# A change to a kernel

A Trainium2 kernel in raw Bass. Each change is traced through the code before it is run; then its result is given, and at the end why.

## The inputs

From the reference program:

~~~python
kernel_name = 'mk_recurrent_d1_jaxref_r8_0afde5'
~~~

The reference program's inputs, by name, type and shape:

~~~text
L0_attn_x: float32 [32, 256, 128]
L0_attn_ln1_w: float32 [128]
L0_attn_ln1_b: float32 [128]
L0_attn_ln2_w: float32 [128]
L0_attn_ln2_b: float32 [128]
L0_attn_time_decay: float32 [128]
L0_attn_time_first: float32 [128]
L0_attn_tmk: float32 [128]
L0_attn_tmv: float32 [128]
L0_attn_tmr: float32 [128]
L0_attn_att_kw: float32 [128, 128]
L0_attn_att_vw: float32 [128, 128]
L0_attn_att_rw: float32 [128, 128]
L0_attn_att_ow: float32 [128, 128]
L0_attn_f_tmk: float32 [128]
L0_attn_f_tmr: float32 [128]
L0_attn_f_kw: float32 [512, 128]
L0_attn_f_rw: float32 [128, 128]
L0_attn_f_vw: float32 [128, 512]
L0_ffn_gate_w: float32 [8, 128]
L0_ffn_shared_gate: float32 [256, 128]
L0_ffn_shared_up: float32 [256, 128]
L0_ffn_shared_down: float32 [128, 256]
L0_ffn_r_gate: float32 [8, 256, 128]
L0_ffn_r_up: float32 [8, 256, 128]
L0_ffn_r_down: float32 [8, 128, 256]
~~~

## The kernel

This version passes the check below. Parts that the changes do not touch are left out, as marked.

~~~python
import concourse.bass as bass
from concourse import mybir
from contextlib import ExitStack
BATCH, SEQ, CH = 32, 256, 128
TOKENS = BATCH * SEQ
P = 128
CHUNK = 512
BPC = CHUNK // SEQ
TPC = CHUNK // P
CHUNKS = TOKENS // CHUNK
TILES = TOKENS // P
FFN = 512
FQ = FFN // P
EXPERTS = 8
EF = 256
EQ = EF // P
GROUP = 4
GT = GROUP * TPC
XTILES = TILES + EXPERTS - 1
XROW = CH + 4
EXW = 2 * EF + EQ * CH
NOWHERE = 1 << 20
EPS = 1e-5
NEG = -1e38
NXS, NEW, NXH, NHX, AHEAD = 12, 5, 8, 3, 4
(V_G1, V_B1, V_G2, V_B2, V_DECAY, V_FIRST, V_TMK, V_TMV, V_TMR, V_FTMK, V_FTMR, V_W) = range(12)
NVEC = 11
K_ID, K_TRI, K_ONE, K_E8, K_CAP, K_TILE, K_TOK = 0, 128, 256, 384, 392, 456, 536
NCST = K_TOK + TILES
EARLY, LATE = 14, 16
E_STEP = 6
def plan():
    steps = [[[] for _ in range(8)] for _ in range(CHUNKS + 2)]
    shared = [("S", m, q) for m in range(EARLY) for q in range(2)] + [("D", EARLY - 1, 0)]
    for k in range(8):
        steps[0][k].append(shared.pop(0))
    for i in range(1, E_STEP):
        for k in (0, 2, 4, 6):
            steps[i][k].append(shared.pop(0))
    steps[E_STEP][0] += shared
    slots = [("E", n) for n in range(-2, XTILES + 2)]
    steps[E_STEP][0] += slots[:2]
    slots = slots[2:]
    width = 9
    for n, slot in enumerate(slots):
        place = n * 8 * width // len(slots)
        steps[E_STEP + place // 8][place % 8].append(slot)
    late = [("S", m, q) for m in range(EARLY, LATE) for q in range(2)] + [("D", LATE - 1, 0)]
    for k, item in zip((0, 1, 2, 3, 4), late):
        steps[CHUNKS][k].append(item)
    for c in range(6):
        steps[CHUNKS - 1][c + 2].append(("Z", c))
    for c in range(6, CHUNKS - 3):
        steps[CHUNKS][c - 6].append(("Z", c))
    for c in range(CHUNKS - 3, CHUNKS + 1):
        steps[CHUNKS + 1][0].append(("Z", c))
    return steps
PLAN = plan()
def program(nc, x, vecs, cst, att_w, f_kw, f_vw, gate_w, sh_up, sh_dn, ex_w, out):
    f32, i32 = mybir.dt.float32, mybir.dt.int32
    ALU, ACT, AX = mybir.AluOpType, mybir.ActivationFunctionType, mybir.AxisListType
    xs_dram = nc.dram_tensor("tokens_by_expert", [XTILES * P, XROW], f32, kind="Internal").ap()
    routed_dram = nc.dram_tensor("routed_out", [TOKENS, CH], f32, kind="Internal").ap()
    ctx = ExitStack()
    with ctx:
        def sb(name, width, dt=f32):
            return ctx.enter_context(nc.sbuf_tensor(name, [P, width], dt))
        def sem(name):
            return ctx.enter_context(nc.semaphore(name))
        def bank(name):
            return ctx.enter_context(nc.psum_tensor(name, [P, CHUNK], f32))
        XN = sb("xn", TILES * XROW)
        XT = sb("xt", TOKENS)
        VEC = sb("vectors", 12)
        CST = sb("consts", NCST)
        ATT = sb("att", 5 * CH)
        FKW = sb("fkw", FFN)
        FVW = sb("fvw", FQ * CH)
        GW = sb("gw", EXPERTS)
        SUP = sb("sup", 2 * EF)
        SDN = sb("sdn", EQ * CH)
        PAD = sb("pad_row", XROW)
        R2 = sb("r2", TILES)
        POS = sb("pos", TILES, i32)
        ET = sb("expert_of_tile", 80, i32)
        NH = sb("minus_half", TILES)
        XI = [sb(f"xi{u}", CHUNK) for u in range(4)]
        BS = [sb(f"bs{u}", TPC * 6) for u in range(2)]
        MV = sb("mv", TILES * 2)
        NM, VE, RS, NB, V2 = (sb(n, TILES) for n in ("nm", "ve", "rs", "nb", "v2"))
        MX, POSF = sb("mx", TILES), sb("posf", TILES)
        RT = sb("rt", 8 * EXPERTS)
        Z1, D1 = sb("z1", CHUNK), sb("d1", CHUNK)
        H1 = sb("h1", BPC * (SEQ + 1))
        XK, XV, XR = sb("xk", CHUNK), sb("xv", CHUNK), sb("xr", CHUNK)
        PP, E1, E2, EV = (sb(n, BPC * (SEQ + 1)) for n in ("pp", "e1", "e2", "ev"))
        BA = sb("bb_aa", 2 * BPC * (SEQ + 1))
        BB, AA = (BA[:, k * BPC * (SEQ + 1):(k + 1) * BPC * (SEQ + 1)] for k in range(2))
        DN, TV = sb("den_num", 2 * CHUNK), sb("tanh_d_and_value", 2 * CHUNK)
        (DEN, NUM), (TT, N2) = ((t[:, 0:CHUNK], t[:, CHUNK:2 * CHUNK]) for t in (DN, TV))
        DD, LQ = sb("dd", CHUNK), sb("lq", CHUNK)
        TR, RW = sb("tr", CHUNK), sb("rw", CHUNK)
# ... lines 103 to 106 left out
        TF, UU = sb("tf", CHUNK), D2
        RK = sb("rk", 2 * CHUNK)
        KK = sb("kk", FQ * CHUNK)
        CAND, OH, CUM = (KK[:, k * TILES * EXPERTS:(k + 1) * TILES * EXPERTS] for k in range(3))
        TG = [sb(f"tg{q}", CHUNK) for q in range(EQ)]
        HS = [sb(f"hs{u}", EQ * CHUNK) for u in range(2)]
        XS = [sb(f"xs{u}", XROW) for u in range(NXS)]
        EW = [sb(f"ew{u}", EXW) for u in range(NEW)]
        XH = [sb(f"xh{u}", P + CH) for u in range(NXH)]
        PX = [sb(f"px{u}", EF) for u in range(2)]
        HX = [sb(f"hx{u}", EF) for u in range(NHX)]
        RR = [EW[u][:, 0:CHUNK] for u in range(4)]
        BK, BV = bank("bank_k"), bank("bank_v")
        FA, FB = bank("bank_fa"), bank("bank_fb")
        FBA = (FB, FA)
        BO = bank("bank_out")
        RING = [bank(f"bank_ring{u}") for u in range(3)]
        GU, BX = RING[0:2], RING[2]
        s_w = sem("vectors_constants_router_loaded")
        s_wa = sem("attention_and_shared_weights_loaded")
        s_fill = sem("xs_dram_filled")
        s_pad = sem("pad_row_made")
        s_init = sem("constants_made")
        s_tok = sem("token_numbers_written")
# ... lines 131 to 135 left out
        s_xn, s_xnt, s_xt = sem("xn_made"), sem("xn_transposed"), sem("xt_made")
# ... lines 137 to 153 left out
                                               sem("kk_even"), sem("kk_odd"))
        s_kv, s_u, s_s = sem("kv"), sem("u"), sem("s")
        s_sg, s_tg, s_su, s_hs = sem("sh_gate"), sem("sh_silu"), sem("sh_up"), sem("sh_h")
        s_sd, s_sh = sem("sh_down"), sem("sh_out")
        s_xs = [sem(f"xs_loaded{u}") for u in range(NXS)]
        s_ew = [sem(f"expert_weights_loaded{u}") for u in range(NEW)]
        s_xsc, s_bx, s_xh = sem("xs_scaled"), sem("x_transposed_and_down"), sem("xh_copied")
        s_gu, s_px, s_hx, s_dn = sem("gate_up"), sem("x_gated"), sem("x_h"), sem("x_down")
        s_yo = [sem(f"y_scattered{u}") for u in range(NXH)]
        s_fx = [sem(f"final_x_loaded{u}") for u in range(4)]
        s_fr_in = [sem(f"final_routed_loaded{u}") for u in range(4)]
        s_fy, s_fw, s_fv, s_fo = sem("final_y"), sem("final_silu"), sem("final_gated"), sem("final_out")
        s_out = [sem(f"out_stored{u}") for u in range(4)]
        ident = CST[:, K_ID:K_ID + P]
        def vec(n):
            return VEC[:, n:n + 1]
        def tiles(ap):
            return ap.rearrange("p (j c) -> p j c", j=TPC)
        def batches(ap):
            return ap.rearrange("p (b t) -> p b t", b=BPC)
        def now(t):
            return t[:, :].rearrange("p (b t) -> p b t", b=BPC)[:, :, 1:SEQ + 1]
        def before(t):
            return t[:, :].rearrange("p (b t) -> p b t", b=BPC)[:, :, 0:SEQ]
        def per_tile(ap):
            return ap.unsqueeze(2).to_broadcast([P, TPC, CH])
        def part(t, c, w):
            return t[:, c * w:(c + 1) * w]
        rows_of_xn = XN[:, :].rearrange("p (n c) -> p n c", c=XROW)
        def xn(c):
            return rows_of_xn[:, c * TPC:(c + 1) * TPC, 0:CH]
        def xn_tile(t):
            return XN[:, t * XROW:t * XROW + CH]
        def stats(t, a, b):
            v = t[:, 2 * a:2 * b].rearrange("p (j s) -> p s j", s=2)
            return v[:, 0, :], v[:, 1, :]
        def rows(dram, c):
            return dram[c * CHUNK:(c + 1) * CHUNK, :].rearrange("(j p) c -> p j c", p=P)
        RT_CHOSEN = 4 * (CHUNKS // GROUP)
        RT_COUNTED = RT_CHOSEN + EXPERTS + 1
        RT_PLACED = RT_COUNTED + 12
        RT_DONE = RT_PLACED + 2
        def sent(n):
            return sum(1 for m in range(2, n) if m % NXH == n % NXH)
        def ring(k):
            return RING[k % 3]
        def transposed(eng, t):
            if t < 4:
                eng.wait_ge(s_bx, t + 1)
            else:
                eng.wait_ge(s_dn, t - 3)
        block = ctx.enter_context(nc.Block())
        def settle(eng):
            eng.sem_inc(s_settled, 1)
        @block.sync
        def _(sp):
            def load_x(c):
                if c >= 4:
                    sp.wait_ge(s_xn, c - 3)
                sp.dma_start(tiles(XI[c % 4][:, :]), rows(x, c)).then_inc(s_xi[c % 4], 16)
            for c in range(4):
                load_x(c)
            for c in range(4, CHUNKS):
                load_x(c)
                if c == CHUNKS - 1:
                    sp.wait_ge(s_pad, 2)
                    sp.dma_start(xs_dram.rearrange("(n p) c -> p n c", p=P),
                                 PAD[:, :].unsqueeze(1).to_broadcast([P, XTILES, XROW])).then_inc(s_fill, 16)
            def load_rows(n):
                if n >= NXS:
                    m = n - NXS + 2
                    sp.wait_ge(s_yo[m % NXH], 16 * (sent(m) + 1))
                sp.dma_start(XS[n % NXS][:, :], xs_dram[n * P:(n + 1) * P, :]).then_inc(s_xs[n % NXS], 16)
            def load_weights(n):
                if n >= NEW:
                    sp.wait_ge(s_dn, n - NEW + 1)
                e = nc.sync.value_load(ET[0:1, n:n + 1], min_val=0, max_val=EXPERTS - 1)
                sp.dma_start(EW[n % NEW][:, :], ex_w[bass.ds(e * P, P), :]).then_inc(s_ew[n % NEW], 16)
            sp.wait_ge(s_rt, RT_DONE)
            for n in range(NEW):
                load_weights(n)
            for c in range(CHUNKS):
                sp.wait_ge(s_sct[c], 16 * TPC)
            for n in range(NEW + AHEAD):
                load_rows(n)
            for n in range(NEW, XTILES):
                load_weights(n)
                if n + AHEAD < XTILES:
                    load_rows(n + AHEAD)
            def load_final_x(c):
                if c >= 4:
                    sp.wait_ge(s_fo, c - 3)
                else:
                    sp.wait_ge(s_xn, CHUNKS)
                sp.dma_start(tiles(XI[c % 4][:, :]), rows(x, c)).then_inc(s_fx[c % 4], 16)
            def load_final_routed(c):
                if c >= 4:
                    sp.wait_ge(s_fy, c - 3)
                sp.dma_start(tiles(RR[c % 4]), rows(routed_dram, c)).then_inc(s_fr_in[c % 4], 16)
            def store(c):
                sp.wait_ge(s_fo, c + 1)
                sp.dma_start(rows(out, c), xn(c)).then_inc(s_out[c % 4], 16)
            for c in range(4):
                load_final_x(c)
            for u in range(NXH):
                sp.wait_ge(s_yo[u], 16 * sum(1 for m in range(2, XTILES + 2) if m % NXH == u))
            for c in range(4):
                load_final_routed(c)
            for c in range(CHUNKS):
                if c + 4 < CHUNKS:
                    load_final_routed(c + 4)
                if c > 0:
                    store(c - 1)
                    if c + 3 < CHUNKS:
                        load_final_x(c + 3)
            store(CHUNKS - 1)
            for u in range(4):
                sp.wait_ge(s_out[u], 16 * (CHUNKS // 4))
        @block.tensor
        def _(pe):
            def first_transpose(c):
                pe.wait_ge(s_xn, c + 1)
                if c >= 2:
                    pe.wait_ge(s_xt, c - 1)
                b = (BO, BV)[c % 2]
                for j in range(TPC):
                    last = nc.tensor.transpose(part(b, j, P), xn_tile(c * TPC + j), ident)
                last.then_inc(s_xnt, 1)
# ... lines 282 to 291 left out
            def routing_prefix():
                pe.wait_ge(s_rt, RT_COUNTED)
                nc.tensor.matmul(FB[:, 0:EXPERTS], CST[:, K_TRI:K_TRI + P], RT[:, 0:EXPERTS], start=True, stop=True)
                nc.tensor.matmul(FB[:, EXPERTS:2 * EXPERTS], CST[:, K_ONE:K_ONE + P], RT[:, 0:EXPERTS],
                                 start=True, stop=True).then_inc(s_rm, 1)
            def z1_transpose(c):
                pe.wait_ge(s_z1, c + 1)
                if c > 0:
                    pe.wait_ge(s_d, c)
                for j in range(TPC):
                    last = nc.tensor.transpose(part(BK, j, P), part(Z1, j, P), ident)
                last.then_inc(s_z1t, 1)
# ... lines 304 to 330 left out
            def z2_transpose(c):
                pe.wait_ge(s_z2, TPC * c + TPC)
                for j in range(TPC):
                    last = nc.tensor.transpose(part(FB, j, P), part(Z2, j, P), ident)
                last.then_inc(s_z2t, 1)
            def ffn_receptance(c):
                pe.wait_ge(s_mix2, 2 * c + 1)
                for j in range(TPC):
                    last = nc.tensor.matmul(part(FB, j, CH), part(XR2, j, P), part(ATT, 4, CH), start=True, stop=True)
                last.then_inc(s_fr, 1)
# ... lines 341 to 367 left out
            def shared_part(m, q):
                if q == 0:
                    if m == EARLY:
                        pe.wait_ge(s_hx, XTILES)
                        pe.wait_ge(s_xh, XTILES + 4)
                    if m > 1:
                        pe.wait_ge(s_sh, m - 1)
                    elif m == 0:
                        pe.wait_ge(s_xt, 1)
                else:
                    pe.wait_ge(s_tg, 2 * m + 1)
                nc.tensor.matmul(ring(5 * m + 3 * q)[:, :], part(SUP, q, P), part(XT, m, CHUNK), start=True, stop=True)\
                  .then_inc(s_sg, 1)
                if q == 1:
                    pe.wait_ge(s_hs, 2 * m + 1)
                elif m > 0:
                    pe.wait_ge(s_tg, 2 * m)
                nc.tensor.matmul(ring(5 * m + 3 * q + 1)[:, :], part(SUP, EQ + q, P), part(XT, m, CHUNK),
                                 start=True, stop=True).then_inc(s_su, 1)
                if q == 0 and m not in (0, EARLY):
                    shared_down(m - 1)
            def expert_slot(n):
                if n == -2:
                    pe.wait_ge(s_hs, 2 * EARLY)
                    pe.wait_ge(s_sh, EARLY)
                if 0 <= n < XTILES:
                    pe.wait_ge(s_xh, n + 1)
                    pe.wait_ge(s_ew[n % NEW], 16 * (n // NEW + 1))
                    if n >= 2:
                        pe.wait_ge(s_hx, n - 1)
                    w, xt = EW[n % NEW], XH[(n - 2) % NXH]
                    for q in range(2 * EQ):
                        last = nc.tensor.matmul(part(GU[n % 2], q, P), part(w, q, P), xt[:, 0:P],
                                                start=True, stop=True)
                    last.then_inc(s_gu, 1)
                if n > -2:
                    pe.wait_ge(s_xh, n + 2)
                if n + 2 < XTILES:
                    pe.wait_ge(s_xsc, n + 3)
                    last = nc.tensor.transpose(BX[:, 0:P], XS[(n + 2) % NXS][:, 0:CH], ident)
                    if n < 2:
                        last.then_inc(s_bx, 1)
                if n >= 2:
                    pe.wait_ge(s_hx, n - 1)
                    w, h = EW[(n - 2) % NEW], HX[(n - 2) % NHX]
                    for q in range(EQ):
                        last = nc.tensor.matmul(BX[:, P:P + CH], part(h, q, P), part(w, 2 * EQ + q, CH),
                                                start=(q == 0), stop=(q == EQ - 1))
                    last.then_inc(s_dn, 1)
            def fill(i, k):
                for kind, n, q in [(item + (0,))[:3] for item in PLAN[i][k]]:
                    if kind == "S":
                        shared_part(n, q)
                    elif kind == "D":
                        shared_down(n)
                    elif kind == "E":
                        expert_slot(n)
# ... lines 425 to 471 left out
        def _(act):
            for dst, src, s in ((VEC[:, 0:NVEC], vecs, s_w), (CST[:, :], cst, s_w), (GW[:, :], gate_w, s_w),
                                (ATT[:, :], att_w, s_wa), (SUP[:, :], sh_up, s_wa), (SDN[:, :], sh_dn, s_wa),
                                (FKW[:, :], f_kw, s_wa), (FVW[:, :], f_vw, s_wa)):
                act.dma_start(dst, src).then_inc(s, 16)
            def first_xn(c):
                act.wait_ge(s_nb, c + 1)
                for j in range(TPC):
                    t = c * TPC + j
                    last = nc.scalar.activation(xn_tile(t), part(XI[c % 4], j, P), ACT.Identity,
                                                bias=NB[:, t:t + 1], scale=RS[:, t:t + 1])
                last.then_inc(s_xn, 1)
            def first_xt(c):
                act.wait_ge(s_xnt, c + 1)
                nc.scalar.activation(part(XT, c, CHUNK), (BO, BV)[c % 2][:, :], ACT.Copy).then_inc(s_xt, 1)
            def second_rstd(a, b, n):
                act.wait_ge(s_v2, 3 * n + 3)
                nc.scalar.activation(R2[:, a:b], V2[:, a:b], ACT.Ln).then_inc(s_r2, 1)
                act.wait_ge(s_r2, 2 * n + 1)
                nc.scalar.activation(R2[:, a:b], R2[:, a:b], ACT.Exp, scale=-0.5).then_inc(s_r2, 1)
            def scores():
                act.wait_ge(s_rt, RT_CHOSEN - 3)
                act.wait_ge(s_tok, 1)
                nc.scalar.activation(rows_of_xn[:, :, CH + 1], MX[:, :], ACT.Sigmoid).then_inc(s_sc, 1)
            def make_h1(c):
                act.wait_ge(s_z1t, c + 1)
                if c > 0:
                    act.wait_ge(s_mix, 3 * c)
                nc.scalar.activation(now(H1), batches(BK[:, :]), ACT.Identity, bias=vec(V_B1), scale=vec(V_G1))\
                  .then_inc(s_h1, 1)
            def decays(c):
                act.wait_ge(s_b, c + 1)
                nc.scalar.activation(now(E2), now(E2), ACT.Exp).then_inc(s_e2, 1)
                act.wait_ge(s_a, c + 1)
                nc.scalar.activation(now(E1), now(E1), ACT.Exp).then_inc(s_e1, 1)
            def tanh_d(c):
                act.wait_ge(s_d, c + 1)
                if c > 0:
                    act.wait_ge(s_num, c)
                nc.scalar.activation(TT, DD[:, :], ACT.Tanh, scale=0.5).then_inc(s_tt, 1)
            def receptance(c):
                act.wait_ge(s_r, c + 1)
                if c > 0:
                    act.wait_ge(s_tn, c)
                nc.scalar.activation(TR[:, :], FA[:, :], ACT.Tanh, scale=0.5).then_inc(s_tr, 1)
            def inverse_of_den(c):
                act.wait_ge(s_num, c + 1)
                if c > 0:
                    act.wait_ge(s_rw, c)
                nc.scalar.activation(LQ[:, :], DEN, ACT.Ln, bias=CST[:, K_ONE:K_ONE + 1]).then_inc(s_lq, 1)
                act.wait_ge(s_lq, c + 1)
                nc.scalar.activation(LQ[:, :], LQ[:, :], ACT.Exp, scale=-1.0).then_inc(s_iq, 1)
# ... lines 524 to 531 left out
            def make_h2(c):
                act.wait_ge(s_z2t, c + 1)
                if c > 0:
                    act.wait_ge(s_mix2, 2 * c)
                nc.scalar.activation(now(H2), batches(FB[:, :]), ACT.Identity, bias=vec(V_B2), scale=vec(V_G2))\
                  .then_inc(s_h2, 1)
            def ffn_tanh(c):
                act.wait_ge(s_fr, c + 1)
                if c > 0:
                    act.wait_ge(s_u, c)
                nc.scalar.activation(TF[:, :], FB[:, :], ACT.Tanh, scale=0.5).then_inc(s_tf, 1)
            def ffn_relu(c, q):
                act.wait_ge(s_fk, 4 * c + q + 1)
                if c > 0 or q >= 2:
                    act.wait_ge((s_kk, s_kd)[q % 2], 2 * c + q // 2)
                nc.scalar.activation(part(RK, q % 2, CHUNK), (FA, FB)[q % 2][:, :], ACT.Relu).then_inc(s_rk, 1)
            def ffn_square(c, q):
                act.wait_ge(s_rk, 4 * c + q + 1)
                if q == 0 and c > 0:
                    act.wait_ge(s_kv, c)
                elif q == 0:
                    act.wait_ge(s_rt, RT_DONE)
                nc.scalar.activation(part(KK, q, CHUNK), part(RK, q % 2, CHUNK), ACT.Square).then_inc(s_kk, 1)
            def shared_out(m):
                act.wait_ge(s_sd, m + 1)
                nc.scalar.activation(part(XT, m, CHUNK), ring(5 * (m + 1) + 2)[:, :], ACT.Copy).then_inc(s_sh, 1)
            def shared_part(m, q):
                act.wait_ge(s_sg, 2 * m + q + 1)
                if m > 0:
                    act.wait_ge(s_hs, 2 * m + q - 1)
                nc.scalar.activation(TG[q][:, :], ring(5 * m + 3 * q)[:, :], ACT.Silu).then_inc(s_tg, 1)
                if q == 0 and m not in (0, EARLY):
                    shared_out(m - 1)
            def scale_rows(n):
                act.wait_ge(s_xs[n % NXS], 16 * (n // NXS + 1))
                xs = XS[n % NXS]
                nc.scalar.activation(xs[:, 0:CH], xs[:, 0:CH], ACT.Identity, scale=xs[:, CH + 1:CH + 2])\
                  .then_inc(s_xsc, 1)
            def expert_slot(n):
                if n == -2:
                    for t in range(3):
                        scale_rows(t)
                a = 0 if n + 2 < XTILES else P
                b = P + CH if n >= 2 else P
                transposed(act, n + 2)
                if n >= 2:
                    act.wait_ge(s_gu, n - 1)
                if n >= 2 + NXH:
                    act.wait_ge(s_yo[n % NXH], 16 * sent(n))
                nc.scalar.activation(XH[n % NXH][:, a:b], BX[:, a:b], ACT.Copy).then_inc(s_xh, 1)
                if 0 <= n < XTILES:
                    act.wait_ge(s_gu, n + 1)
                    nc.scalar.activation(PX[n % 2][:, :], GU[n % 2][:, 0:EF], ACT.Silu).then_inc(s_px, 1)
                if 3 <= n + 4 < XTILES:
                    scale_rows(n + 4)
            def final_part(c):
                if c < CHUNKS:
                    act.wait_ge(s_fy, c + 1)
                    nc.scalar.activation(part(XT, c, CHUNK), part(XT, c, CHUNK), ACT.Silu).then_inc(s_fw, 1)
            def fill(i, k):
                for kind, n, q in [(item + (0,))[:3] for item in PLAN[i][k]]:
                    if kind == "S":
                        shared_part(n, q)
                    elif kind == "D":
                        shared_out(n)
                    elif kind == "E":
                        expert_slot(n)
                    elif kind == "Z":
                        final_part(n)
            def step(i):
                C, T, P1 = 0 < i <= CHUNKS, i < CHUNKS, i + 1 < CHUNKS
# ... lines 603 to 641 left out
            for c in range(CHUNKS):
# ... lines 643 to 645 left out
                if c == 5:
                    second_rstd(0, GT, 0)
                    act.wait_ge(s_wa, 16 * 5)
                    nc.scalar.activation(part(ATT, 3, CH), part(ATT, 3, CH), ACT.Copy, scale=0.5).then_inc(s_half, 1)
                if c == 10:
                    act.wait_ge(s_init, 3)
                    make_h1(0)
            first_xt(CHUNKS - 1)
            second_rstd(GT, TILES, 1)
            decays(0)
            scores()
            nc.scalar.preload_act_table_set("silu_and_others")
            for i in range(CHUNKS + 2):
                step(i)
        @block.gpsimd
        def _(pool):
            nc.gpsimd.memset(PAD[:, :], 0.0).then_inc(s_pad, 1)
            pool.wait_ge(s_pad, 1)
            nc.gpsimd.memset(PAD[:, CH:CH + 1].bitcast(i32), NOWHERE).then_inc(s_pad, 1)
            nc.gpsimd.memset(NH[:, :], -0.5).then_inc(s_init, 1)
            nc.gpsimd.memset(PP[:, :], NEG).then_inc(s_init, 1)
            for t in (H1, H2, E1, E2, EV, BA):
                last = nc.gpsimd.memset(t[:, :], 0.0)
            last.then_inc(s_init, 1)
            nc.gpsimd.memset(rows_of_xn[:, :, CH:XROW], 0.0).then_inc(s_init, 1)
            pool.wait_ge(s_init, 4)
            def token_numbers():
                pool.wait_ge(s_w, 16 * 3)
                nc.gpsimd.tensor_copy(rows_of_xn[:, :, CH].bitcast(i32), CST[:, K_TOK:K_TOK + TILES]).then_inc(s_tok, 1)
            def first(c):
                a, b = c * TPC, (c + 1) * TPC
                mean, var = stats(MV, a, b)
                pool.wait_ge(s_mv, TPC * (c + 1))
                settle(pool)
                nc.gpsimd.tensor_scalar(VE[:, a:b], var, EPS, None, ALU.add).then_inc(s_ve, 1)
                nc.gpsimd.tensor_scalar(NM[:, a:b], mean, -1.0, None, ALU.mult).then_inc(s_nm, 1)
                pool.wait_ge(s_ve, c + 1)
                nc.gpsimd.tensor_tensor(RS[:, a:b], VE[:, a:b], NH[:, 0:TPC], ALU.pow).then_inc(s_rs, 1)
                pool.wait_ge(s_nm, c + 1)
                pool.wait_ge(s_rs, c + 1)
                nc.gpsimd.tensor_tensor(NB[:, a:b], NM[:, a:b], RS[:, a:b], ALU.mult).then_inc(s_nb, 1)
            def second_variance(a, b, n):
                mean, var = stats(MV, a, b)
                nc.gpsimd.tensor_tensor(V2[:, a:b], RS[:, a:b], var, ALU.mult).then_inc(s_v2, 1)
                pool.wait_ge(s_v2, 3 * n + 1)
                nc.gpsimd.tensor_tensor(V2[:, a:b], V2[:, a:b], RS[:, a:b], ALU.mult).then_inc(s_v2, 1)
                pool.wait_ge(s_v2, 3 * n + 2)
                nc.gpsimd.tensor_scalar(V2[:, a:b], V2[:, a:b], EPS, None, ALU.add).then_inc(s_v2, 1)
            def make_d1(c):
                pool.wait_ge(s_h1, c + 1)
                if c > 0:
                    pool.wait_ge(s_mix, 3 * c)
                nc.gpsimd.tensor_tensor(batches(D1[:, :]), now(H1), before(H1), ALU.subtract).then_inc(s_d1, 1)
            def rstd_of_x2(c):
                mean, var = stats(MV2, 0, TPC)
                pool.wait_ge(s_mv2, TPC * (c + 1))
                if c > 0:
                    pool.wait_ge(s_z2, TPC * c)
                settle(pool)
                nc.gpsimd.tensor_scalar(SM2[:, 0:TPC], var, EPS, None, ALU.add).then_inc(s_sm2, 1)
                nc.gpsimd.tensor_scalar(SM2[:, 2 * TPC:3 * TPC], mean, -1.0, None, ALU.mult).then_inc(s_nm2, 1)
                pool.wait_ge(s_sm2, c + 1)
                nc.gpsimd.tensor_tensor(SM2[:, TPC:2 * TPC], SM2[:, 0:TPC], NH[:, 0:TPC], ALU.pow).then_inc(s_rs2, 1)
                pool.wait_ge(s_nm2, c + 1)
                pool.wait_ge(s_rs2, c + 1)
                nc.gpsimd.tensor_tensor(SM2[:, 2 * TPC:3 * TPC], SM2[:, 2 * TPC:3 * TPC], SM2[:, TPC:2 * TPC],
                                        ALU.mult).then_inc(s_nb2, 1)
            def make_rw(c):
                pool.wait_ge(s_tn, c + 1)
                pool.wait_ge(s_iq, c + 1)
                if c > 0:
                    pool.wait_ge(s_att, c)
                nc.gpsimd.tensor_tensor(RW[:, :], NUM, LQ[:, :], ALU.mult).then_inc(s_rw, 1)
            def scatter_rows(t):
                settle(pool)
                nc.gpsimd.indirect_dma_start(
                    xs_dram, bass.IndirectOffsetOnAxis(ap=POS[:, t:t + 1], axis=0),
                    XN[:, t * XROW:(t + 1) * XROW], None).then_inc(s_sct[t // TPC], 16)
            def expert_slot(n):
                if n >= 2:
                    pool.wait_ge(s_xh, n + 3)
                    settle(pool)
                    nc.gpsimd.indirect_dma_start(
                        routed_dram, bass.IndirectOffsetOnAxis(ap=XS[(n - 2) % NXS][:, CH:CH + 1].bitcast(i32), axis=0),
                        XH[n % NXH][:, P:P + CH], None,
                        bounds_check=TOKENS - 1, oob_is_err=False).then_inc(s_yo[n % NXH], 16)
            def fill(i, k):
                for kind, n, q in [(item + (0,))[:3] for item in PLAN[i][k]]:
                    if kind == "E":
                        expert_slot(n)
            sending = iter(range(TILES))
            def scatter(count):
                for _, t in zip(range(count), sending):
                    scatter_rows(t)
            def step(i):
                C, T, P1 = 0 < i <= CHUNKS, i < CHUNKS, i + 1 < CHUNKS
                if C:
                    rstd_of_x2(i - 1)
                if P1:
                    make_d1(i + 1)
                for k in range(4):
                    fill(i, k)
                if 0 < i < E_STEP:
                    scatter(12)
                for k in range(4, 8):
                    fill(i, k)
                if i == 0:
                    pool.wait_ge(s_fill, 16)
                    pool.wait_ge(s_rt, RT_PLACED)
                    pool.wait_ge(s_sc, 1)
                    pool.wait_ge(s_tok, 1)
                    scatter(4)
                if T:
                    make_rw(i)
            token_numbers()
            for c in range(CHUNKS):
                first(c)
                if c == 3:
                    second_variance(0, GT, 0)
            second_variance(GT, TILES, 1)
            make_d1(0)
            for i in range(CHUNKS + 2):
                step(i)
        @block.vector
        def _(dve):
            def first_stats(c):
                dve.wait_ge(s_xi[c % 4], 16 * (c // 4 + 1))
                if c > 1:
                    dve.wait_ge(s_mv, TPC * (c - 1))
                for j in range(TPC):
                    nc.vector.bn_stats(part(BS[c % 2], j, 6), part(XI[c % 4], j, P)).then_inc(s_bn, 1)
            def first_aggregate(c):
                dve.wait_ge(s_bn, TPC * c + TPC)
                settle(dve)
                for j in range(TPC):
                    nc.vector.bn_aggr(part(MV, c * TPC + j, 2), part(BS[c % 2], j, 6)).then_inc(s_mv, 1)
            done = [0]
            def link(ins):
                done[0] += 1
                ins.then_inc(s_rt, 1)
                dve.wait_ge(s_rt, done[0])
            E, J = EXPERTS, TILES
# ... lines 788 to 805 left out
            def routing_counts():
                dve.wait_ge(s_oh, CHUNKS // GROUP)
                for e in range(E):
                    link(nc.vector.tensor_tensor_scan(cum[:, e, :], CST[:, K_ONE:K_ONE + J], oh[:, e, :], 0.0,
                                                      ALU.mult, ALU.add))
                link(nc.vector.tensor_copy(tot, cum[:, :, J - 1]))
# ... lines 812 to 822 left out
            def routing_rows():
# ... lines 824 to 827 left out
                X = 72
                last = CAND[0:1, 0:X * (E - 1)].rearrange("p (n e) -> p n e", e=E - 1)
                link(nc.vector.tensor_tensor(last, CST[0:1, K_TILE:K_TILE + X].unsqueeze(2).to_broadcast([1, X, E - 1]),
                                             upto[0:1, 0:E - 1].unsqueeze(1).to_broadcast([1, X, E - 1]), ALU.is_ge))
                nc.vector.tensor_reduce(CUM[0:1, 0:X], last, AX.X, ALU.add).then_inc(s_oh, 1)
                dve.wait_ge(s_oh, CHUNKS // GROUP + 1)
                link(nc.vector.tensor_copy(ET[0:1, 0:X], CUM[0:1, 0:X]))
            def make_z1(c):
                dve.wait_ge(s_r2, 2 if c < GROUP else 4)
                dve.wait_ge(s_xn, c + 1)
                if c > 0:
                    dve.wait_ge(s_z1t, c)
                nc.vector.tensor_tensor(tiles(Z1[:, :]), xn(c), per_tile(part(R2, c, TPC)), ALU.mult)\
                  .then_inc(s_z1, 1)
            def time_mixes(c):
                dve.wait_ge(s_d1, c + 1)
                if c > 0:
                    dve.wait_ge(s_r, c)
                for dst, m in ((XK, V_TMK), (XV, V_TMV), (XR, V_TMR)):
                    nc.vector.scalar_tensor_tensor(batches(dst[:, :]), batches(D1[:, :]), vec(m), before(H1),
                                                   ALU.mult, ALU.add).then_inc(s_mix, 1)
            def running_max(c):
                dve.wait_ge(s_k, c + 1)
                for b in range(BPC):
                    o = b * (SEQ + 1) + 1
                    nc.vector.tensor_tensor_scan(PP[:, o:o + SEQ], vec(V_W).to_broadcast([P, SEQ]),
                                                 part(BK, b, SEQ), NEG, ALU.add, ALU.max).then_inc(s_pp, 1)
            def differences(c):
                dve.wait_ge(s_pp, 2 * c + 2)
# ... lines 857 to 865 left out
            def wkv_b(c):
                dve.wait_ge(s_e2, c + 1)
                dve.wait_ge(s_v, c + 1)
                nc.vector.tensor_tensor(now(EV), now(E2), batches(BV[:, :]), ALU.mult).then_inc(s_ev, 1)
                dve.wait_ge(s_e1, c + 1)
                nc.vector.tensor_tensor_scan(BB, E1[:, :], E2[:, :], 0.0, ALU.mult, ALU.add).then_inc(s_bb, 1)
            def wkv_a(c):
                dve.wait_ge(s_ev, c + 1)
                nc.vector.tensor_tensor_scan(AA, E1[:, :], EV[:, :], 0.0, ALU.mult, ALU.add).then_inc(s_aa, 1)
                dve.wait_ge(s_tt, c + 1)
                nc.vector.scalar_tensor_tensor(N2, TT, 1.0, BV[:, :], ALU.subtract, ALU.mult).then_inc(s_n2, 1)
            def den_and_num(c):
                dve.wait_ge(s_bb, c + 1)
# ... lines 879 to 883 left out
                tt = batches(TT).unsqueeze(1).to_broadcast([P, 2, BPC, SEQ])
                nc.vector.scalar_tensor_tensor(dn, tt, 1.0, ba, ALU.add, ALU.mult).then_inc(s_w1b, 1)
                dve.wait_ge(s_w1b, c + 1)
                dve.wait_ge(s_n2, c + 1)
                nc.vector.tensor_tensor(DN[:, :], DN[:, :], TV[:, :], ALU.subtract).then_inc(s_num, 1)
            def make_tn(c):
                dve.wait_ge(s_num, c + 1)
                dve.wait_ge(s_tr, c + 1)
                nc.vector.scalar_tensor_tensor(NUM, TR[:, :], 1.0, NUM, ALU.add, ALU.mult)\
                  .then_inc(s_tn, 1)
            def make_x2(c):
                dve.wait_ge(s_att, c + 1)
                if c > 0:
                    dve.wait_ge(s_s, c)
                    dve.wait_ge(s_z2, TPC * c)
                nc.vector.tensor_tensor(tiles(X2[:, :]), tiles(FB[:, :]), xn(c), ALU.add).then_inc(s_x2, 1)
                dve.wait_ge(s_x2, c + 1)
                for j in range(TPC):
# ... lines 902 to 906 left out
            def channel_mixes(c):
# ... lines 908 to 913 left out
                for dst, m in ((XR2, V_FTMR), (XK2, V_FTMK)):
                    nc.vector.scalar_tensor_tensor(batches(dst[:, :]), batches(D2[:, :]), vec(m), before(H2),
                                                   ALU.mult, ALU.add).then_inc(s_mix2, 1)
            def ffn_square(c, q):
                dve.wait_ge(s_rk, 4 * c + q + 1)
                if q == 1 and c > 0:
                    dve.wait_ge(s_kv, c)
                rk = part(RK, 1, CHUNK)
                nc.vector.tensor_tensor(part(KK, q, CHUNK), rk, rk, ALU.mult).then_inc(s_kd, 1)
            def make_s(c):
                dve.wait_ge(s_kv, c + 1)
                dve.wait_ge(s_tf, c + 1)
                nc.vector.scalar_tensor_tensor(UU[:, :], TF[:, :], 1.0, BO[:, :], ALU.add, ALU.mult).then_inc(s_u, 1)
                dve.wait_ge(s_u, c + 1)
                dve.wait_ge(s_sct[c], 16 * TPC)
                nc.vector.scalar_tensor_tensor(xn(c), tiles(UU[:, :]), 0.5, tiles(X2[:, :]), ALU.mult, ALU.add)\
                  .then_inc(s_s, 1)
            def shared_part(m, q):
                dve.wait_ge(s_tg, 2 * m + q + 1)
                dve.wait_ge(s_su, 2 * m + q + 1)
                if q == 0 and m > 1:
                    dve.wait_ge(s_sd, m - 1)
                nc.vector.tensor_tensor(part(HS[m % 2], q, CHUNK), TG[q][:, :], ring(5 * m + 3 * q + 1)[:, :], ALU.mult)\
                  .then_inc(s_hs, 1)
            def expert_slot(n):
                if 0 <= n < XTILES:
                    dve.wait_ge(s_px, n + 1)
                    if n >= NHX:
                        dve.wait_ge(s_dn, n - NHX + 1)
                    nc.vector.tensor_tensor(HX[n % NHX][:, :], PX[n % 2][:, :], GU[n % 2][:, EF:2 * EF], ALU.mult)\
                      .then_inc(s_hx, 1)
            def final_part(c):
                if c > 0:
                    dve.wait_ge(s_fw, c)
                    dve.wait_ge(s_s, c)
                    nc.vector.tensor_tensor(xn(c - 1), tiles(part(XT, c - 1, CHUNK)), xn(c - 1), ALU.mult)\
                      .then_inc(s_fv, 1)
                if c < CHUNKS:
                    dve.wait_ge(s_fr_in[c % 4], 16 * (c // 4 + 1))
                    dve.wait_ge(s_sh, c + 1)
                    nc.vector.tensor_tensor(part(XT, c, CHUNK), RR[c % 4], part(XT, c, CHUNK), ALU.add).then_inc(s_fy, 1)
                if c > 0:
                    u = (c - 1) % 4
                    dve.wait_ge(s_fv, c)
                    dve.wait_ge(s_fx[u], 16 * ((c - 1) // 4 + 1))
                    nc.vector.tensor_tensor(xn(c - 1), xn(c - 1), tiles(XI[u][:, :]), ALU.add).then_inc(s_fo, 1)
            def fill(i, k):
                for kind, n, q in [(item + (0,))[:3] for item in PLAN[i][k]]:
                    if kind == "S":
                        shared_part(n, q)
                    elif kind == "E":
                        expert_slot(n)
                    elif kind == "Z":
                        final_part(n)
            def step(i):
                C, T, P1 = 0 < i <= CHUNKS, i < CHUNKS, i + 1 < CHUNKS
# ... lines 970 to 1009 left out
            for c in range(CHUNKS):
# ... lines 1011 to 1013 left out
                if c == 1:
                    dve.wait_ge(s_w, 16 * 3)
                    dve.wait_ge(s_w0, 1)
                    nc.vector.tensor_scalar(vec(V_W), vec(V_W), -1.0, None, ALU.mult).then_inc(s_w1, 1)
                    dve.wait_ge(s_w1, 1)
                    dve.wait_ge(s_init, 3)
# ... lines 1020 to 1032 left out
def constants():
    import numpy as np
    c = np.zeros((P, NCST), np.float32)
    p = np.arange(P)
    c[:, K_ID:K_ID + P] = np.eye(P)
    c[:, K_TRI:K_TRI + P] = p[:, None] < p[None, :]
    c[:, K_ONE:K_ONE + P] = 1.0
    c[:, K_E8:K_E8 + EXPERTS] = EXPERTS - np.arange(EXPERTS)
    c[:, K_CAP:K_CAP + TILES] = P * np.arange(TILES)
    c[:, K_TILE:K_TILE + 80] = np.arange(80)
    c[:, K_TOK:K_TOK + TILES] = P * np.arange(TILES)[None, :] + p[:, None]
    return c
def kernel(**inputs):
    import numpy as np
    import concourse.bacc as bacc
    from concourse.bass_utils import run_bass_kernel_spmd
    a = {k[3:]: np.asarray(v) for k, v in inputs.items()}
    vecs = np.stack([a["attn_" + k] for k in (
        "ln1_w", "ln1_b", "ln2_w", "ln2_b", "time_decay", "time_first", "tmk", "tmv", "tmr", "f_tmk", "f_tmr")], 1)
    att = np.concatenate([a["attn_" + k].T for k in ("att_kw", "att_vw", "att_rw", "att_ow", "f_rw")], 1)
    arrays = {
        "x": a["attn_x"].reshape(TOKENS, CH),
        "vecs": vecs,
        "cst": constants(),
        "att_w": att,
        "f_kw": a["attn_f_kw"].T,
        "f_vw": a["attn_f_vw"].T.reshape(FQ, P, CH).transpose(1, 0, 2).reshape(P, FQ * CH),
        "gate_w": a["ffn_gate_w"].T,
        "sh_up": np.concatenate([a["ffn_shared_gate"].T, a["ffn_shared_up"].T], 1),
        "sh_dn": a["ffn_shared_down"].T.reshape(EQ, P, CH).transpose(1, 0, 2).reshape(P, EQ * CH),
        "ex_w": np.concatenate([
            a["ffn_r_gate"].transpose(0, 2, 1), a["ffn_r_up"].transpose(0, 2, 1),
            a["ffn_r_down"].transpose(0, 2, 1).reshape(EXPERTS, EQ, P, CH).transpose(0, 2, 1, 3)
            .reshape(EXPERTS, P, EQ * CH)], 2).reshape(EXPERTS * P, EXW),
    }
    arrays = {k: np.ascontiguousarray(v) for k, v in arrays.items()}
    nc = bacc.Bacc("TRN2", target_bir_lowering=False, num_devices=1)
    args = {k: nc.dram_tensor(k, v.shape, mybir.dt.from_np(v.dtype), kind="ExternalInput").ap()
            for k, v in arrays.items()}
    args["out"] = nc.dram_tensor("out", (TOKENS, CH), mybir.dt.float32, kind="ExternalOutput").ap()
    program(nc, **args)
    r = run_bass_kernel_spmd(nc, [arrays], core_ids=[0])
    return r.results[0]["out"].reshape(BATCH, SEQ, CH)
~~~

## The check

Each version is built for the chip and then run in the instruction-level simulator with its race detector on. The run must end, and the outputs must be finite and agree with the reference within bounds. A version can fail by a data race, a semaphore race, a deadlock, NaN or inf, wrong values, a read of memory that it has not written, or a refusal by the build. The simulator fills memory that was never written with NaN and refuses most reads of bytes that still belong to an earlier tile.

## Change 1, to the kernel above

~~~diff
--- before.py
+++ after.py
@@ -19,14 +19,13 @@
 XTILES = TILES + EXPERTS - 1
 XROW = CH + 4
 EXW = 2 * EF + EQ * CH
-NOWHERE = 1 << 20
 EPS = 1e-5
 NEG = -1e38
 NXS, NEW, NXH, NHX, AHEAD = 12, 5, 8, 3, 4
 (V_G1, V_B1, V_G2, V_B2, V_DECAY, V_FIRST, V_TMK, V_TMV, V_TMR, V_FTMK, V_FTMR, V_W) = range(12)
 NVEC = 11
 K_ID, K_TRI, K_ONE, K_E8, K_CAP, K_TILE, K_TOK = 0, 128, 256, 384, 392, 456, 536
-NCST = K_TOK + TILES
+NCST = K_TOK + TILES + 1
 EARLY, LATE = 14, 16
 E_STEP = 6
 def plan():
@@ -60,7 +59,7 @@
     f32, i32 = mybir.dt.float32, mybir.dt.int32
     ALU, ACT, AX = mybir.AluOpType, mybir.ActivationFunctionType, mybir.AxisListType
     xs_dram = nc.dram_tensor("tokens_by_expert", [XTILES * P, XROW], f32, kind="Internal").ap()
-    routed_dram = nc.dram_tensor("routed_out", [TOKENS, CH], f32, kind="Internal").ap()
+    ffn_dram = nc.dram_tensor("ffn_out", [TOKENS + P, CH], f32, kind="Internal").ap()
     ctx = ExitStack()
     with ctx:
         def sb(name, width, dt=f32):
@@ -115,7 +114,8 @@
         XH = [sb(f"xh{u}", P + CH) for u in range(NXH)]
         PX = [sb(f"px{u}", EF) for u in range(2)]
         HX = [sb(f"hx{u}", EF) for u in range(NHX)]
-        RR = [EW[u][:, 0:CHUNK] for u in range(4)]
+        SO = [XI[u][:, :] for u in range(4)]
+        FO = [EW[u][:, 0:CHUNK] for u in range(4)] + SO
         BK, BV = bank("bank_k"), bank("bank_v")
         FA, FB = bank("bank_fa"), bank("bank_fb")
         FBA = (FB, FA)
@@ -160,9 +160,10 @@
         s_xsc, s_bx, s_xh = sem("xs_scaled"), sem("x_transposed_and_down"), sem("xh_copied")
         s_gu, s_px, s_hx, s_dn = sem("gate_up"), sem("x_gated"), sem("x_h"), sem("x_down")
         s_yo = [sem(f"y_scattered{u}") for u in range(NXH)]
-        s_fx = [sem(f"final_x_loaded{u}") for u in range(4)]
-        s_fr_in = [sem(f"final_routed_loaded{u}") for u in range(4)]
-        s_fy, s_fw, s_fv, s_fo = sem("final_y"), sem("final_silu"), sem("final_gated"), sem("final_out")
+        s_so = [sem(f"shared_out_stored{u}") for u in range(4)]
+        s_zero, s_pre = sem("unwritten_rows_cleared"), sem("x_copied_to_out")
+        s_fin = [sem(f"final_sum_loaded{u}") for u in range(8)]
+        s_fy, s_fw, s_fv = sem("final_y"), sem("final_silu"), sem("final_gated")
         s_out = [sem(f"out_stored{u}") for u in range(4)]
         ident = CST[:, K_ID:K_ID + P]
         def vec(n):
@@ -211,6 +212,9 @@
                 if c >= 4:
                     sp.wait_ge(s_xn, c - 3)
                 sp.dma_start(tiles(XI[c % 4][:, :]), rows(x, c)).then_inc(s_xi[c % 4], 16)
+            def store_shared(m):
+                sp.wait_ge(s_sh, m + 1)
+                sp.dma_start(rows(ffn_dram, m), tiles(SO[m % 4])).then_inc(s_so[m % 4], 16)
             for c in range(4):
                 load_x(c)
             for c in range(4, CHUNKS):
@@ -219,6 +223,9 @@
                     sp.wait_ge(s_pad, 2)
                     sp.dma_start(xs_dram.rearrange("(n p) c -> p n c", p=P),
                                  PAD[:, :].unsqueeze(1).to_broadcast([P, XTILES, XROW])).then_inc(s_fill, 16)
+                    n = (TOKENS + P - EARLY * CHUNK) // P
+                    sp.dma_start(ffn_dram[EARLY * CHUNK:TOKENS + P, :].rearrange("(n p) c -> p n c", p=P),
+                                 PAD[:, 0:CH].unsqueeze(1).to_broadcast([P, n, CH])).then_inc(s_zero, 16)
             def load_rows(n):
                 if n >= NXS:
                     m = n - NXS + 2
@@ -232,41 +239,27 @@
             sp.wait_ge(s_rt, RT_DONE)
             for n in range(NEW):
                 load_weights(n)
+            sp.dma_start(out, x).then_inc(s_pre, 16)
+            for m in range(EARLY - 2):
+                store_shared(m)
             for c in range(CHUNKS):
                 sp.wait_ge(s_sct[c], 16 * TPC)
             for n in range(NEW + AHEAD):
                 load_rows(n)
+            for m in range(EARLY - 2, EARLY):
+                store_shared(m)
             for n in range(NEW, XTILES):
                 load_weights(n)
                 if n + AHEAD < XTILES:
                     load_rows(n + AHEAD)
-            def load_final_x(c):
-                if c >= 4:
-                    sp.wait_ge(s_fo, c - 3)
-                else:
-                    sp.wait_ge(s_xn, CHUNKS)
-                sp.dma_start(tiles(XI[c % 4][:, :]), rows(x, c)).then_inc(s_fx[c % 4], 16)
-            def load_final_routed(c):
-                if c >= 4:
-                    sp.wait_ge(s_fy, c - 3)
-                sp.dma_start(tiles(RR[c % 4]), rows(routed_dram, c)).then_inc(s_fr_in[c % 4], 16)
-            def store(c):
-                sp.wait_ge(s_fo, c + 1)
-                sp.dma_start(rows(out, c), xn(c)).then_inc(s_out[c % 4], 16)
-            for c in range(4):
-                load_final_x(c)
+            def load_final(c):
+                if c >= 8:
+                    sp.wait_ge(s_fv, c - 7)
+                sp.dma_start(tiles(FO[c % 8]), rows(ffn_dram, c)).then_inc(s_fin[c % 8], 16)
             for u in range(NXH):
                 sp.wait_ge(s_yo[u], 16 * sum(1 for m in range(2, XTILES + 2) if m % NXH == u))
-            for c in range(4):
-                load_final_routed(c)
             for c in range(CHUNKS):
-                if c + 4 < CHUNKS:
-                    load_final_routed(c + 4)
-                if c > 0:
-                    store(c - 1)
-                    if c + 3 < CHUNKS:
-                        load_final_x(c + 3)
-            store(CHUNKS - 1)
+                load_final(c)
             for u in range(4):
                 sp.wait_ge(s_out[u], 16 * (CHUNKS // 4))
         @block.tensor
@@ -554,7 +547,12 @@
                 nc.scalar.activation(part(KK, q, CHUNK), part(RK, q % 2, CHUNK), ACT.Square).then_inc(s_kk, 1)
             def shared_out(m):
                 act.wait_ge(s_sd, m + 1)
-                nc.scalar.activation(part(XT, m, CHUNK), ring(5 * (m + 1) + 2)[:, :], ACT.Copy).then_inc(s_sh, 1)
+                if m < 4:
+                    act.wait_ge(s_xn, CHUNKS)
+                elif m < EARLY:
+                    act.wait_ge(s_so[m % 4], 16 * (m // 4))
+                dst = SO[m % 4] if m < EARLY else part(XT, m, CHUNK)
+                nc.scalar.activation(dst, ring(5 * (m + 1) + 2)[:, :], ACT.Copy).then_inc(s_sh, 1)
             def shared_part(m, q):
                 act.wait_ge(s_sg, 2 * m + q + 1)
                 if m > 0:
@@ -586,8 +584,10 @@
                     scale_rows(n + 4)
             def final_part(c):
                 if c < CHUNKS:
-                    act.wait_ge(s_fy, c + 1)
-                    nc.scalar.activation(part(XT, c, CHUNK), part(XT, c, CHUNK), ACT.Silu).then_inc(s_fw, 1)
+                    act.wait_ge(s_fin[c % 8], 16 * (c // 8 + 1))
+                    if c >= EARLY:
+                        act.wait_ge(s_fy, c - EARLY + 1)
+                    nc.scalar.activation(FO[c % 8], FO[c % 8], ACT.Silu).then_inc(s_fw, 1)
             def fill(i, k):
                 for kind, n, q in [(item + (0,))[:3] for item in PLAN[i][k]]:
                     if kind == "S":
@@ -660,8 +660,6 @@
         @block.gpsimd
         def _(pool):
             nc.gpsimd.memset(PAD[:, :], 0.0).then_inc(s_pad, 1)
-            pool.wait_ge(s_pad, 1)
-            nc.gpsimd.memset(PAD[:, CH:CH + 1].bitcast(i32), NOWHERE).then_inc(s_pad, 1)
             nc.gpsimd.memset(NH[:, :], -0.5).then_inc(s_init, 1)
             nc.gpsimd.memset(PP[:, :], NEG).then_inc(s_init, 1)
             for t in (H1, H2, E1, E2, EV, BA):
@@ -671,6 +669,8 @@
             pool.wait_ge(s_init, 4)
             def token_numbers():
                 pool.wait_ge(s_w, 16 * 3)
+                pool.wait_ge(s_pad, 1)
+                nc.gpsimd.tensor_copy(PAD[:, CH:CH + 1].bitcast(i32), CST[:, K_TOK + TILES:NCST]).then_inc(s_pad, 1)
                 nc.gpsimd.tensor_copy(rows_of_xn[:, :, CH].bitcast(i32), CST[:, K_TOK:K_TOK + TILES]).then_inc(s_tok, 1)
             def first(c):
                 a, b = c * TPC, (c + 1) * TPC
@@ -723,16 +723,29 @@
                     XN[:, t * XROW:(t + 1) * XROW], None).then_inc(s_sct[t // TPC], 16)
             def expert_slot(n):
                 if n >= 2:
+                    if n == 2:
+                        for u in range(4):
+                            pool.wait_ge(s_so[u], 16 * sum(1 for m in range(EARLY) if m % 4 == u))
+                        pool.wait_ge(s_zero, 16)
                     pool.wait_ge(s_xh, n + 3)
                     settle(pool)
                     nc.gpsimd.indirect_dma_start(
-                        routed_dram, bass.IndirectOffsetOnAxis(ap=XS[(n - 2) % NXS][:, CH:CH + 1].bitcast(i32), axis=0),
+                        ffn_dram, bass.IndirectOffsetOnAxis(ap=XS[(n - 2) % NXS][:, CH:CH + 1].bitcast(i32), axis=0),
                         XH[n % NXH][:, P:P + CH], None,
-                        bounds_check=TOKENS - 1, oob_is_err=False).then_inc(s_yo[n % NXH], 16)
+                        compute_op=ALU.add).then_inc(s_yo[n % NXH], 16)
+            def final_part(c):
+                if c > 0:
+                    if c == 1:
+                        pool.wait_ge(s_pre, 16)
+                    pool.wait_ge(s_fv, c)
+                    settle(pool)
+                    nc.gpsimd.dma_start(rows(out, c - 1), xn(c - 1), accum_op=ALU.add).then_inc(s_out[(c - 1) % 4], 16)
             def fill(i, k):
                 for kind, n, q in [(item + (0,))[:3] for item in PLAN[i][k]]:
                     if kind == "E":
                         expert_slot(n)
+                    elif kind == "Z":
+                        final_part(n)
             sending = iter(range(TILES))
             def scatter(count):
                 for _, t in zip(range(count), sending):
@@ -943,20 +956,14 @@
                     nc.vector.tensor_tensor(HX[n % NHX][:, :], PX[n % 2][:, :], GU[n % 2][:, EF:2 * EF], ALU.mult)\
                       .then_inc(s_hx, 1)
             def final_part(c):
+                if EARLY <= c < CHUNKS:
+                    dve.wait_ge(s_fin[c % 8], 16 * (c // 8 + 1))
+                    dve.wait_ge(s_sh, c + 1)
+                    nc.vector.tensor_tensor(FO[c % 8], FO[c % 8], part(XT, c, CHUNK), ALU.add).then_inc(s_fy, 1)
                 if c > 0:
                     dve.wait_ge(s_fw, c)
                     dve.wait_ge(s_s, c)
-                    nc.vector.tensor_tensor(xn(c - 1), tiles(part(XT, c - 1, CHUNK)), xn(c - 1), ALU.mult)\
-                      .then_inc(s_fv, 1)
-                if c < CHUNKS:
-                    dve.wait_ge(s_fr_in[c % 4], 16 * (c // 4 + 1))
-                    dve.wait_ge(s_sh, c + 1)
-                    nc.vector.tensor_tensor(part(XT, c, CHUNK), RR[c % 4], part(XT, c, CHUNK), ALU.add).then_inc(s_fy, 1)
-                if c > 0:
-                    u = (c - 1) % 4
-                    dve.wait_ge(s_fv, c)
-                    dve.wait_ge(s_fx[u], 16 * ((c - 1) // 4 + 1))
-                    nc.vector.tensor_tensor(xn(c - 1), xn(c - 1), tiles(XI[u][:, :]), ALU.add).then_inc(s_fo, 1)
+                    nc.vector.tensor_tensor(xn(c - 1), tiles(FO[(c - 1) % 8]), xn(c - 1), ALU.mult).then_inc(s_fv, 1)
             def fill(i, k):
                 for kind, n, q in [(item + (0,))[:3] for item in PLAN[i][k]]:
                     if kind == "S":
@@ -1040,7 +1047,7 @@
     c[:, K_E8:K_E8 + EXPERTS] = EXPERTS - np.arange(EXPERTS)
     c[:, K_CAP:K_CAP + TILES] = P * np.arange(TILES)
     c[:, K_TILE:K_TILE + 80] = np.arange(80)
-    c[:, K_TOK:K_TOK + TILES] = P * np.arange(TILES)[None, :] + p[:, None]
+    c[:, K_TOK:NCST] = P * np.arange(TILES + 1)[None, :] + p[:, None]
     return c
 def kernel(**inputs):
     import numpy as np
~~~

### Trace

1. Hunks in order.
- Constants: `NOWHERE` goes; `NCST` gains one column, filled with 8192+p.
- DRAM: `routed_dram` becomes `ffn_dram`, 8192+128 = 8320 rows.
- SBUF aliases: `SO` = XI[0..3]; `FO` = EW[0..3] first 512 columns, then XI[0..3].
- Semaphores: s_so[4], s_zero, s_pre and s_fin[8] are added; s_fx, s_fr_in and s_fo go.
- SP: `store_shared`, a clear of rows 7168..8319, `out <- x`, `load_final`; the old final loads and stores go.
- ACT: `shared_out` targets SO for m<14; the final Silu runs on FO.
- Pool: PAD column from CST; the routed scatter becomes an accumulate; new `final_part` accumulates into `out`.
- DVE: `final_part` reduced to the late add and the gate.

2. PAD. Memset raises s_pad to 1; `token_numbers` waits for it and for s_w 48, then writes column CH and raises s_pad to 2. SP waits `s_pad, 2` before both broadcast DMAs. The clear takes n = (8320-7168)/128 = 9 row groups from PAD[:,0:128], which stays zero. The copy converts f32 8192+p to i32 exactly. Pad indices 8192..8319 lie inside 8320 rows, so the lost bounds check leaves no access outside.

3. Is XI free when SO is written? `shared_out` for m<4 waits `s_xn, 16`. Each s_xn increment follows DVE's bn_stats through s_bn, s_mv, Pool's s_nb, so DVE and ACT reads and the loads are finished. For m=4 the wait is s_so[0]>=16 (store 0), for m=8 32 (stores 0, 4), for m=13 s_so[1]>=48 (stores 1, 5, 9). Store m cannot be issued before that wait passed, so no increment of another DMA can fill the count.

4. Can SP and ACT lock? By PLAN, step 0 holds S(0..3), steps 1 to 5 four items each: 8+20 = 28, all of S(0..13); D(13) sits in step 6, k=0. `shared_out(4)` runs at S(5,0), step 1, and needs SP past `s_rt, RT_DONE`. Pool's step 0 already needs RT_PLACED, two links below RT_DONE, and those links need no shared output in the printed part; DVE's place for them is in the left-out step. SP then stores m=0..11 with s_sh up to 12, which S(12,0) in step 5 supplies. Next come s_sct (Pool's 4+60 = 64 scatters, no SP dependence past the stores already issued), loads 0..8 without a slot wait, then stores 12 and 13, needing s_sh 14 from D(13). The expert slots that follow do not precede D(13) in step 6. The chain is open-ended in the right direction.

5. Order on ffn_dram. Rows 0..7167 come from the stores, the rest from the clear. Pool at n=2 waits s_so totals: u=0 and 1 have 4 stores (64), u=2 and 3 have 3 (48), and `s_zero, 16`. All plain writes land before the first accumulate. SP waits all s_yo before `load_final`. No unwritten row is read.

6. Do accumulates in flight touch the same rows? The slot for n waits `s_xh, n + 3`; ACT's slot n waited for s_yo of n-8, so scatters eight apart are ordered, neighbouring ones are not. Real tokens: MX gives one score and POS one row per token, so their rows are distinct. Pad rows are not: there are 71*128-8192 = 896 of them, and partition p of every pad row points at 8192+p. Trailing tiles with pads can therefore have accumulates on the same rows in flight together. The Trainium skill warns that an addition landing in between is lost. What is lost here: pad x is 0 and score 0, so y is 0, and rows 8192 up are never loaded (`rows(ffn_dram, c)` ends at 8191). Values cannot suffer. Whether the detector compares the rows of indirect accumulates on one queue is not shown; this stays open as a possible race.

7. Final loads. EW reuse: the last s_yo follows s_xh, and ACT's slot 72 waits s_dn 71, so PE's reads of EW have ended; XI's stores ended by step 5. Load 8 waits s_fv 1, the gate's read of FO[0]; load 15 waits s_fv 8, FO[7]. s_fin[0] cannot mix loads 0 and 8, because s_fv 1 follows ACT's wait for 16.

8. Final compute. c=0: ACT waits s_fin[0]>=16, Silu in place, s_fw 1; DVE at Z1 gates into xn(0), s_fv 1. c=7 uses FO[7]. c=14: DVE waits s_fin[6]>=32 and s_sh 15, adds XT, s_fy 1; ACT waits s_fy 1. DVE at Z14 adds before it waits s_fw 14, which is ACT's Z13, so no cycle. c=16: gate of 15 only.

9. Pool's Z in step 15. Z1..Z5 wait s_fv 1..5 ahead of `make_rw(15)`. If DVE needed that result before Z5 at k=7 there would be a lock; DVE's order is in the left-out step. Pool's expert slots at k=7 of earlier steps likewise sit before `make_rw(i)` and depend, through s_dn and s_hx, on DVE fills a few places earlier. That makes a late make_x2 probable, without proving it.

10. `out`. SP copies x into out, s_pre 16; Pool waits it at c=1, then s_fv c, then issues an accumulate from GpSimd, which the Trainium skill makes the legal issuer. Chunks are disjoint, so no two accumulates share bytes. Each s_out gets 4*16 = 64, as SP's last wait asks. x + gate*Silu is the former sum. No one writes xn after its s_fv.

11. Weighing. Numbers, counts and reuse hold. The riskiest new access is the accumulate into ffn_dram; for real tokens it closes on the s_so and s_zero waits at n==2, while the shared dump rows leave a possible race report. A lock in step 15 ranks behind it. The forecast is a pass, with the dump rows as the main doubt.

Verdict before the run: it passes the check (chance of passing: 66 in 100).

### Result

The version failed with a data race.

~~~text
RaceCondition: Single-core race (core 0)
READ(ffn_out) without proper synchronization with prior op WRITE(ffn_out) that updates y_scattered3 to 144, but this READ only waited on y_scattered3 >= 128. Both are SDMA packets (numbered per (queue, engine) ring, over the whole run, in the order their producers registered them): prior is packet #129 on SWDGE queue 0 (qPoolDynamic) engine 10; current is packet #130 on SWDGE queue 0 (qPoolDynamic) engine 10: same ring (engine 10), but no packet from #129 up to (not including) #130 carries DMB, and a bit on the later packet itself orders nothing before it. Remedy: DMB on the earlier packet (or [cut]
Prior Instruction I-6500 :  PL DMACopy out=[dt.float32@ffn_out_set:[[128, 8320], [1, 128]]] in=[dt.float32@xh3_set+128:[[256, 128], [1, 128]], dt.int32@xs5_set+128:[[132, 128], [1, 1]], R[Pool_last_index_6498]] queue=qPoolDynamic mode=Copy oob_is_err=True cce_op=AluOpType.add single_packet=False ant_dge_precooked=False  update:S[y_scattered3]+=16
Current Instruction I-6505 :  PL DMACopy out=[dt.float32@ffn_out_set:[[128, 8320], [1, 128]]] in=[dt.float32@xh4_set+128:[[256, 128], [1, 128]], dt.int32@xs6_set+128:[[132, 128], [1, 1]], R[Pool_last_index_6503]] queue=qPoolDynamic mode=Copy oob_is_err=True cce_op=AluOpType.add single_packet=False ant_dge_precooked=False  update:S[y_scattered4]+=16
~~~

## Trying a fix

Step 6 found this: y_scattered3 at 144 is slot 67 (tile 65, xs5, xh3), y_scattered4 is slot 68 (tile 66, xs6, xh4). Their pads share dump rows of ffn_out; slot 68 knows only 128, slot 59. Each accumulate must await its predecessor's full count. The remedy text is cut.

~~~diff
--- before.py
+++ after.py
@@ -728,4 +728,6 @@
                             pool.wait_ge(s_so[u], 16 * sum(1 for m in range(EARLY) if m % 4 == u))
                         pool.wait_ge(s_zero, 16)
+                    else:
+                        pool.wait_ge(s_yo[(n - 1) % NXH], 16 * (sent(n - 1) + 1))
                     pool.wait_ge(s_xh, n + 3)
                     settle(pool)
~~~

Slot 68 now waits s_yo[3] for 16 * (8 + 1) = 144, exactly the missing count, and every slot from 3 on does likewise, so all accumulates are ordered through Pool. The wait needs only a DMA already issued, so it adds no cycle. The next increment of that semaphore comes eight slots later, after the wait. The accumulates into out use disjoint chunks; a fault hidden behind this one in the final part is the main risk. Chance of passing: 86 in 100.

The patched version passed the check.

The pass confirms that ordering the accumulates clears the report; it was not run on a chip. The message prints no row numbers, and the lines that make `POS` are left out; that the shared rows are dump rows follows from step 6, by which real tokens have distinct rows. The patch cures the fault but over-orders: scatters without a shared row now wait too, so up to eight no longer overlap. "Each accumulate must await its predecessor's full count" is too strong: disjoint rows need no wait. "The next increment of that semaphore comes eight slots later" is false there: slot 67's is the last on s_yo[3].

## Why change 1 failed

An accumulating scatter reads its destination. Within one ring a later packet's write follows an earlier packet's read, but a read after an earlier write is not ordered; the Trainium skill's DMA page asks for the earlier DMA's semaphore.

Before the change pads carried `NOWHERE`, beyond `bounds_check=TOKENS - 1`, and were not written.

On a chip the lost addition would be 0 into a row that `load_final` never reads; not run.

The trace in hindsight. Step 6 had the overlap, then left it open because "Whether the detector compares the rows of indirect accumulates on one queue is not shown". Step 11 turned that doubt into a pass.

The check as stated runs a race detector, and a data race fails whatever the values. So the doubt deserved more weight.

Evaluating `16 * sent(n)` for a late slot and asking which wait on Pool's path covers that slot's own scatter before the next one would have shown the gap.

The harmlessness argument in step 6 is right, but it bears on the chip, not on the check.

To carry over. When a DMA accumulates, check that it and every other DMA write in flight beside it have disjoint destination rows, dump rows for padding included, or are ordered, for example by a wait on the earlier one's semaphore, even where the lost values do not matter.
